# A change to a kernel

A Trainium2 kernel in raw Bass. Each change is traced through the code before it is run; then its result is given, and at the end why.

## The inputs

The reference program's inputs, by name, type and shape:

~~~text
L0_attn_x: float32 [2, 1024, 128]
L0_attn_norm_w: float32 [128]
L0_attn_Wq: float32 [128, 128]
L0_attn_Wk: float32 [128, 128]
L0_attn_Wv: float32 [128, 128]
L0_attn_Wqf: float32 [8, 16]
L0_attn_Wkf: float32 [8, 16]
L0_attn_Wout: float32 [256, 128]
L0_ffn_Wgate: float32 [128, 8]
L0_ffn_bgate: float32 [8]
L0_ffn_W1: float32 [8, 128, 256]
L0_ffn_b1: float32 [8, 256]
L0_ffn_W2: float32 [8, 128, 256]
L0_ffn_b2: float32 [8, 256]
L0_ffn_Wg: float32 [8, 256, 256]
L0_ffn_bg: float32 [8, 256]
L0_ffn_Wl: float32 [8, 256, 256]
L0_ffn_bl: float32 [8, 256]
L0_ffn_W3: float32 [8, 256, 128]
L0_ffn_b3: float32 [8, 128]
~~~

## The kernel

This version passes the check below. Parts that the changes do not touch are left out, as marked.

~~~python
from contextlib import ExitStack
import numpy as np
import concourse.bass as bass
from concourse import mybir
ALU = mybir.AluOpType
ACT = mybir.ActivationFunctionType
AX = mybir.AxisListType
F32 = mybir.dt.float32
BF16 = mybir.dt.bfloat16
B, T, D = 2, 1024, 128
H, HD = 16, 8
WINDOW = 64
CH = 128
NC = B * T // CH
GC = 4
NG = NC // GC
GT = GC * CH
UNITS = 4
UD = HD + 1
# ... lines 20 to 30 left out
E, F = 8, 256
# ... lines 32 to 34 left out
ROW = D + 2 * E
# ... lines 36 to 39 left out
def constants():
# ... lines 41 to 70 left out
    vals = np.zeros((CH, NC, 2, 2), np.float32)
# ... lines 72 to 85 left out
def build(nc, ins, con, out):
    with ExitStack() as ctx:
        sb = lambda n, s, d=F32: ctx.enter_context(nc.sbuf_tensor(n, s, d))
        sem = lambda n: ctx.enter_context(nc.semaphore(n))
# ... lines 90 to 117 left out
        h_tok = sb("h_tok", [CH, GC, D])
        hT = sb("hT", [D, WINDOW + N])
        kv_tok = sb("kv_tok", [CH, NC, 3, D])
        rest = sb("rest", [D, 3, GT])
        w12_ = sb("w12", [D, E * 2 * F])
        wgl_ = sb("wgl", [128, E * 2 * 2 * F])
# ... lines 124 to 154 left out
        vals = sb("vals", [CH, NC, 2, 2])
        before = sb("before", [128, 128], BF16)
        ones = sb("ones", [128, 128], BF16)
        count = sb("count", [128, E])
# ... lines 159 to 163 left out
        onehot = sb("onehot", [CH, 2, E])
        member = sb("member", [CH, E], BF16)
        egap = sb("egap", [CH, 1])
        wsum = sb("wsum", [CH, 1])
        parts2 = sb("parts2", [CH, 2, 2, E])
        place = sb("place", [CH, E])
        placed = sb("placed", [CH, 2, E])
        slotf = sb("slotf", [CH, 2])
        slot = sb("slot", [CH, 2, 2], mybir.dt.uint32)
        routed_row = sb("routed_row", [CH, 2, ROW])
# ... lines 174 to 183 left out
        w12 = w12_[:].rearrange("p (e f) -> p e f", e=E)
        wgl = wgl_[:].rearrange("p (e k f) -> p e k f", e=E, k=2)
        b3 = sb("b3", [128, E, D])
        w3 = sb("w3", [128, E, 2, D])
        biasT = sb("biasT", [128, E, 8])
        bcol = sb("bcol", [128, 4, 8])
        late0 = kv_tok[:].rearrange("p c w d -> p (c w d)")
        wb12 = late0[:, 0:8 * F].rearrange("p (a f) -> p a f", a=4)
        wbgl = late0[:, 8 * F:16 * F].rearrange("p (a k f) -> p a k f", a=2, k=2)
# ... lines 193 to 197 left out
        xin = sb("xin", [CH, 4, ROW])
        mweight = sb("mweight", [CH, 4])
        mrowid = sb("mrowid", [CH, 4], mybir.dt.uint32)
        res = [ks_[:].rearrange("p a w h t -> p (a w h t)").bitcast(F32)[:, 2048 * k:2048 * (k + 1)].rearrange("p (c d) -> p c d", c=NC) for k in range(2)]
# ... lines 202 to 207 stand in the diff
        still_ready = sem("still_ready")
        wstep, wstep_c = sem("wstep"), sem("wstep_c")
        mv_ready, ve_ready, pow_ready, rb_ready, h_ready = (sem(n) for n in ("mv_ready", "ve_ready", "pow_ready", "rb_ready", "h_ready"))
        hps_ready, hT_ready = sem("hps_ready"), sem("hT_ready")
        proj_ready, part0, rest1, part1, part2 = (sem(n) for n in ("proj_ready", "part0", "rest1", "part1", "part2"))
        kv_proj, kv_even, kv_odd = sem("kv_proj"), sem("kv_even"), sem("kv_odd")
# ... lines 214 to 220 left out
        t_out, t_cat, cat_copied, wout_ready = (sem(n) for n in ("t_out", "t_cat", "cat_copied", "wout_ready"))
        den_ready, rec_ready, att_ready = (sem(n) for n in ("den_ready", "rec_ready", "att_ready"))
        xaffine, xh_ready, x1_ready, st2_done, mv2_ready, ve2_ready, rstd2_ready, h2_ready = (
            sem(n) for n in ("xaffine", "xh_ready", "x1_ready", "st2_done", "mv2_ready", "ve2_ready", "rstd2_ready", "h2_ready"))
# ... lines 225 to 228 left out
        (r_logit, r_top, r_idx, r_idxf, r_oh, r_member, r_egap, r_ws, r_w, r_w2, r_tmp, r_row, r_place, r_placed, r_slotf, r_slot,
         r_count, pos_ready, staged, scattered) = tuple(sem(n) for n in (
             "r_logit", "r_top", "r_idx", "r_idxf", "r_oh", "r_member", "r_egap", "r_ws", "r_w", "r_w2", "r_tmp", "r_row", "r_place",
             "r_placed", "r_slotf", "r_slot", "r_count", "pos_ready", "staged")) + ([sem("scattered0"), sem("scattered1")],)
        tab, tail_ready, table_ready, padded, first_padded = sem("tab"), sem("tail_ready"), sem("table_ready"), sem("padded"), sem("first_padded")
        e_in = sem("e_in")
# ... lines 235 to 242 left out
        TX, X2, X1, G, L, Y = SQ, ST, A, (OUT0, OUT1), (KV, TR), PHI
        def slot32(tile, h):
            lo = 128 * (h // 4 % 2) + 32 * (h % 4)
            return tile[:, h // 8, lo:lo + 32]
        def values16(tile, lo, hi):
            return tile.rearrange("p a (r x) -> p a r x", r=2)[:, :, :, 0:128].rearrange("p a r (g f) -> p a r g f", f=32)[:, :, :, :, lo:hi]
        def folded(c):
            return c % (T // CH) != T // CH - 1, c - c // (T // CH)
        def run_steps(engine, step, places=()):
# ... lines 252 to 259 left out
            known = {}
            for j in range(-2, NT + 1):
                for d in places:
                    if 0 <= j + d < NT:
                        expert_of(j + d)
# ... lines 265 to 271 stand in the diff
        def part_of(g, t, part):
            if t == 1:
                return kp[:, part, bass.ds(g * GT + WINDOW, GT)]
# ... lines 275 to 280 stand in the diff
                row = engine.value_load(tail_i[0:1, e:e + 1], min_val=0, max_val=E * REGION - CH)
                engine.dma_start(routed[bass.ds(row, CH), :], padrows[:]).then_inc(padded, 16)
        block = ctx.enter_context(nc.Block())
        @block.sync
        def _(sp):
            for g in range(NG):
                sp.dma_start(x_all[:, g * GC:(g + 1) * GC], x_dram[:, g * GC:(g + 1) * GC]).then_inc(x_in[g], 16)
            for dst, src in ((wfeat[:, 0, :], ins["WqfT"]), (wfeat[:, 1, :], ins["WkfT"]), (blockdiag[:], con["blockdiag"]), (wqT[:], ins["WqT"])):
                sp.dma_start(dst, src).then_inc(f_in, 16)
# ... lines 290 to 294 left out
            for dst, name in ((minus_ident, "minus_ident"), (sums, "sums"), (epslin, "epslin")):
                sp.dma_start(dst[:].rearrange("r a f -> r (a f)") if name == "sums" else dst[:], con[name]).then_inc(c_in, 16)
            def router_in():
                for dst, name in ((iota8, "iota8"), (region0, "region0"), (vals[:].rearrange("p c k w -> p (c k w)"), "vals"), (before, "before"), (ones, "ones"),
                                  (padrows, "padrows"), (tiles, "tiles"), (count, "region0")):
                    sp.dma_start(dst[:], con[name]).then_inc(r_in, 16)
                sp.dma_start(wout[:, 0, :], ins["Wout"][0:D, :]).then_inc(r_in, 16)
                sp.dma_start(wout[:, 1, :], ins["Wout"][D:2 * D, :]).then_inc(r_in, 16)
                sp.dma_start(wgate[:], ins["Wgate"]).then_inc(r_in, 16)
                sp.dma_start(bgate[:], ins["bgate"].rearrange("(a e) -> a e", a=1).to_broadcast([128, E])).then_inc(r_in, 16)
            def write_parts(g):
                sp.wait_ge(part2, 3 * (g + 1))
                for p in range(3):
                    sp.dma_start(qa_parts[p, :, :, :, g * GT:(g + 1) * GT].rearrange("d a h t -> h d a t"),
                                 qa[:, :, p, g * GT:(g + 1) * GT]).then_inc(parts_out[g], 16)
                    lo = WINDOW + g * GT if g else 0
                    sp.dma_start(k_parts[2 - p, :, :, lo:WINDOW + (g + 1) * GT].rearrange("d h t -> h d t"),
                                 kp[:, p, lo:WINDOW + (g + 1) * GT]).then_inc(parts_out[g], 16)
# ... lines 313 to 316 left out
            def load_keys(c, p, w, landed):
                for s, qp, kpp, n in RUNS:
                    lo = c * CH + w * WINDOW
                    sp.dma_start(ks[HD * s:HD * (s + n), p, w],
                                 k_parts[kpp:kpp + n, :, :, lo:lo + CH].rearrange("s d h t -> (s d) h t")).then_inc(landed, 16)
# ... lines 322 to 337 left out
            sp.wait_ge(parts_out[0], 16 * WRITES)
            sp.wait_ge(s_in, 16 * 8)
            load_stack(0)
            write_parts(1)
            load_stack(1)
# ... lines 343 to 353 stand in the diff
                        sp.wait_ge(parts_out[g], 16 * WRITES)
# ... lines 355 to 362 stand in the diff
            def load_tile(j, k):
                if j >= 4:
                    sp.wait_ge(tx_ready, j - 3)
                    sp.wait_ge(meta_copied, j - 3)
                if j < E:
# ... lines 368 to 371 left out
                if j >= E:
# ... lines 373 to 375 left out
                    sp.dma_start(wb12[:, k, :], w12[:, bass.ds(e, 1), :].rearrange("p a f -> p (a f)")).then_inc(wb12_in[k], 16)
            for j in range(4):
                load_tile(j, j)
            sp.wait_ge(e_in, 16 * N_E)
# ... lines 380 to 389 left out
            for g in range(NG):
                sp.dma_start(res[0][:, g * GC:(g + 1) * GC], half_of_results(0)[:, g * GC:(g + 1) * GC]).then_inc(res_in[g], 16)
            for g in range(NG):
                sp.wait_ge(out_sum, g + 1)
                sp.dma_start(out.rearrange("b (c p) d -> p (b c) d", p=CH)[:, g * GC:(g + 1) * GC], x_all[:, g * GC:(g + 1) * GC]).then_inc(done, 16)
            sp.wait_ge(done, 16 * NG)
        @block.tensor
        def _(pe):
            mm = nc.tensor.matmul
            def keep_running(times, cols):
                for _ in range(times):
                    mm(ps[:, PHI, 0:cols], still[:, 0:128], still[:, 0:cols], start=True, stop=True)
            def weights_folded():
                pe.wait_ge(f_in, 16 * N_F)
                mm(ps[:, KV, 0:D], wfeat[:, 0, :], wfeat[:, 1, :], start=True, stop=True).then_inc(wstep, 1)
                pe.wait_ge(wstep_c, 1)
                mm(ps[:, PHI, 0:D], wqT[:], mblk[:], start=True, stop=True).then_inc(wstep, 1)
            def transposes(g):
                pe.wait_ge(h_ready, g + 1)
                if not isinstance(g, int) or g:
                    pe.wait_ge(hT_ready, g)
                for cc in range(GC):
                    t = nc.tensor.transpose(ps[:, TR, cc * CH:(cc + 1) * CH], h_tok[:, cc, :], ident[:])
                t.then_inc(hps_ready, 1)
            def group(g, last):
                pe.wait_ge(hT_ready, g + 1)
                if not g:
                    pe.wait_ge(w_in, 16 * N_W)
                for t, w in enumerate((wq[:], wkv[:, 0, :], wa[:])):
                    if not isinstance(g, int) or g:
                        pe.wait_ge(rest1, 3 * (g - 1) + t + 1)
                    if not g and t == 2:
                        weights_folded()
                        pe.wait_ge(wstep_c, 2)
                    mm(ps[:, SQ + t, :], w, hT[:, bass.ds(g * GT + WINDOW, GT)], start=True, stop=True).then_inc(proj_ready, 1)
# ... lines 425 to 433 stand in the diff
                       start=True, stop=True).then_inc(kv_proj, 1)
            pe.wait_ge(still_ready, 1)
            keep_running(18, 512)
            pe.wait_ge(i_in, 16)
# ... lines 438 to 440 left out
                group(g, g == NG - 1)
            pe.wait_ge(kv_even, NC // 2)
            pe.wait_ge(kv_odd, NC // 2)
            pe.wait_ge(rest1, 3 * NG)
# ... lines 445 to 452 stand in the diff
                    pe.wait_ge(r_in, 16 * N_R)
                if u == 0 and has[1]:
                    pe.wait_ge(evac_done, 2 * c)
                    if c < NC and folded(c - 1)[0]:
                        pe.wait_ge(state_done, folded(c - 1)[1] + 1)
                    if c > 1:
                        pe.wait_ge(x1_ready, c - 1)
                    if c > 2:
                        pe.wait_ge(r_logit, c - 2)
                    for k in range(2):
                        nc.tensor.transpose(ps[:, TR, k * CH:(k + 1) * CH], linT[:, 1 - p, k, :], ident[:])
                    for k in range(2):
                        t = nc.tensor.transpose(ps[:, TR, (2 + k) * CH:(3 + k) * CH], winT[:, 1 - p, k, :], ident[:])
                    t.then_inc(t_out, 1)
                if u == 1 and (has[1] or has[2]):
                    if has[1]:
                        pe.wait_ge(att_ready, c)
# ... lines 470 to 476 stand in the diff
                        for k in range(2):
                            t = nc.tensor.transpose(ps[:, TR, k * CH:(k + 1) * CH], att[:, k * H:(k + 1) * H].rearrange("p h d -> p (h d)"), ident[:])
                    if has[2]:
                        pe.wait_ge(h2_ready, c - 1)
                        t = nc.tensor.transpose(ps[:, TR, 2 * CH:3 * CH], h2[:, p, :], ident[:])
# ... lines 482 to 488 stand in the diff
                        t = mm(ps[:, TR, 384:384 + D], catT[:, 1, :], wout[:, 1, :], start=False, stop=True)
                    if has[2]:
# ... lines 491 to 498 stand in the diff
                    pe.wait_ge(keys0_in[p], (QUARTER + 16 * (1 - p)) * (i + 1))
                    pe.wait_ge(win_in[p], QUARTER * (i + 1))
                if not isinstance(n, int) or n:
                    pe.wait_ge(max_done, n)
                j, hf = u // 2, u % 2
                for hh in range(8):
                    h = 8 * hf + hh
                    r = WINDOW * (hh % 2)
                    t = mm(ps[r:r + WINDOW, SQ, (hh // 2) * CH:(hh // 2 + 1) * CH], qs[:, p, h, j * WINDOW:(j + 1) * WINDOW],
                           ks[:, p, j, h, :], start=True, stop=True)
                t.then_inc(sq_ready, 1)
            def linear_scores(n, u, p):
# ... lines 511 to 513 left out
                if not isinstance(n, int) or n:
                    pe.wait_ge(square_done, n)
                for g in range(4):
                    t = mm(ps[:, A, g * CH:(g + 1) * CH], ks[:, p, 1, 4 * u + g, :], as_[:, p, 4 * u + g, :], start=True, stop=True)
                t.then_inc(a_ready, 1)
                if u % 2 == 0:
                    if n:
                        pe.wait_ge(phisq_done, n // 2)
                    for r in range(2):
                        t = mm(ps[0:PR, PHI, :], sums[:, r, :], as_[:, p, 4 * (u + r):4 * (u + r) + 4, :], start=r == 0, stop=r == 1)
                    t.then_inc(phi_ready, 1)
            def chunk(c, p, i):
                later, kf = folded(c)
                for u in range(UNITS):
# ... lines 528 to 535 left out
                    if later and u == 3:
                        pe.wait_ge(state_t_ready, kf + 1)
                        if c:
                            pe.wait_ge(x1_ready, c)
                        if c > 1:
                            pe.wait_ge(r_logit, c - 1)
                        for a in range(2):
                            t = nc.tensor.transpose(ps[0:PR, TR, a * CH:(a + 1) * CH], state_t[:, a * PR:(a + 1) * PR], ident[:])
# ... lines 544 to 547 left out
                    for hh in range(8):
                        h = 8 * hf + hh
                        mm(ps[:, ST, hh * WINDOW:(hh + 1) * WINDOW], ks[:, p, j, h, :], qs[:, p, h, j * WINDOW:(j + 1) * WINDOW],
                           start=(hh == 0), stop=False, skip_group_check=True)
                    for pr in range(4):
                        for part in (mhigh, mlow):
                            t = mm(ps[:, ST, pr * CH:(pr + 1) * CH], part[:, u % 2, pr:pr + 1].to_broadcast([128, 128]), minus_ident[:],
# ... lines 555 to 562 left out
                    bank = OUT0 + pair % 2
                    if u % 2 == 0:
# ... lines 565 to 571 left out
                        for g in range(4):
                            t = mm(ps[32 * g:32 * g + 32, bank, 0:CH], state[:, c % 2, j, 32 * g:32 * g + 32], phiq[:, pair % 2, g, :],
# ... lines 574 to 576 left out
                    if later and u < 2:
# ... lines 578 to 581 left out
                        for r in range(2):
                            for g in range(4):
                                t = mm(ps[32 * g:32 * g + 32, KV, u * PR + r * FS:u * PR + (r + 1) * FS], slot32(v1[:, p, 1], 8 * u + 4 * r + g),
# ... lines 585 to 588 left out
                    for g in range(4):
                        mm(ps[32 * g:32 * g + 32, bank, 0:CH], slot32(v1[:, p, 1], 4 * u + g), amat[:, u % 2, g, :],
                           start=False, stop=True, skip_group_check=True)
                    pe.wait_ge(exp_done, n + 1)
                    for hh in range(8):
                        g, r = hh % 4, hh // 4
                        at = CH + hf * WINDOW
                        t = mm(ps[32 * g:32 * g + 32, bank, at:at + WINDOW], slot32(v1[:, p, j], 8 * hf + hh),
# ... lines 597 to 606 left out
            pe.wait_ge(x1_ready, NC)
            pe.wait_ge(r_count, NC)
            keep_running(30, 512)
            pe.wait_ge(e_in, 16 * N_E)
            def flat(ap):
                return ap.rearrange("p a f -> p (a f)")
            def step(j, k, turn, expert):
                on = lambda d: 0 <= j + d < NT
                half = lambda h: slice(h * 128, (h + 1) * 128)
                if j == -1:
                    keep_running(6, 128)
                if on(1):
                    q = (k + 1) % 2
                    w = w12[:, j + 1, :] if j + 1 < E else wb12[:, (k + 1) % 4, :]
# ... lines 621 to 625 left out
                    for h in range(2):
                        t = mm(ps[:, X2, half(h)], w[:, F + h * 128:F + (h + 1) * 128], xT[:, q, :], start=True, stop=True)
                    t.then_inc(x2_ready, 1)
                    for h in range(2):
                        t = mm(ps[:, X1, half(h)], w[:, half(h)], xT[:, q, :], start=True, stop=True)
                    t.then_inc(x1w_ready, 1)
                if on(-1):
# ... lines 633 to 636 left out
                    for h in range(2):
                        t = mm(ps[:, Y, 0:D], o[:, q, h, :], flat(w3[:, bass.ds(e, 1), h, :]), start=(h == 0), stop=(h == 1))
# ... lines 639 to 644 left out
                if on(0):
                    q = k % 2
                    w = wgl[:, j] if j < E else wbgl[:, q]
# ... lines 648 to 652 left out
                    for h in range(2):
                        for r in range(2):
                            t = mm(ps[:, G[h], 0:CH], w[:, r, half(h)], z[:, q, r, :], start=(r == 0), stop=(r == 1))
# ... lines 656 to 658 left out
                    for h in range(2):
                        for r in range(2):
                            t = mm(ps[:, L[h], 0:CH], w[:, r, F + h * 128:F + (h + 1) * 128], z[:, q, r, :],
# ... lines 662 to 665 left out
        def _(act):
            a_ = nc.scalar.activation
            act.dma_start(ident[:], con["ident"]).then_inc(i_in, 16)
            act.dma_start(norm_w[:], ins["norm_w"].rearrange("(d a) -> d a", a=1)).then_inc(n_in, 16)
            for dst, src in ((wq[:], ins["Wq"]), (wkv[:, 0, :], ins["Wk"]), (wkv[:, 1, :], ins["Wv"])):
                act.dma_start(dst, src).then_inc(w_in, 16)
            act.wait_ge(n_in, 16)
            def normed(g):
                act.wait_ge(hps_ready, g + 1)
                a_(hT[:, bass.ds(g * GT + WINDOW, GT)], ps[:, TR, :], ACT.Copy, scale=norm_w[:, 0:1]).then_inc(hT_ready, 1)
            def group(g, last):
                for t in range(3):
                    if not g and t == 2:
                        act.wait_ge(wstep, 2)
                        nc.scalar.mul(wa[:], ps[:, PHI, 0:D], 0.5).then_inc(wstep_c, 1)
                    act.wait_ge(proj_ready, 3 * g + t + 1)
                    a_(part_of(g, t, 0), ps[:, SQ + t, :], ACT.Copy, scale=float(HD) ** -0.5 if t == 0 else 1.0).then_inc(part0, 1)
                for t in range(3):
                    act.wait_ge(rest1, 3 * g + t + 1)
                    nc.scalar.copy(part_of(g, t, 1), rest[:, t, :]).then_inc(part1, 1)
                if not last:
# ... lines 687 to 693 stand in the diff
            def gap_exp(r):
                act.wait_ge(r_top, r + 1)
                a_(egap[:], top[:, 0:1], ACT.Exp, scale=-1.0, bias=top[:, 1:2]).then_inc(r_egap, 1)
            def post(c, u):
# ... lines 698 to 700 left out
                if u == 0 and has[1]:
                    if c > 1:
                        act.wait_ge(x1_ready, c - 1)
                    a_(xh[:], x_all[:, c - 1, :], ACT.Identity, scale=xscale[:, c - 1:c], bias=xbias[:, c - 1:c]).then_inc(xh_ready, 1)
                if u == 1 and (has[1] or has[2]):
                    lo, hi = (0 if has[1] else 2), (3 if has[2] else 2)
                    act.wait_ge(t_cat, c)
                    nc.scalar.copy(catT[:, lo:hi].rearrange("p k t -> p (k t)"), ps[:, TR, lo * CH:hi * CH]).then_inc(cat_copied, 1)
                if u == 3 and has[2] and c >= NC:
                    gap_exp(c - 2)
            def squares(n, u):
                act.wait_ge(a_ready, n + 1)
                if not isinstance(n, int) or n > 1:
                    act.wait_ge(out_ready, n - 1)
                a_(amat[:, u % 2].rearrange("p g t -> p (g t)"), ps[:, A, :], ACT.Square).then_inc(square_done, 1)
                if u % 2 == 0:
                    act.wait_ge(phi_ready, n // 2 + 1)
                    a_(phiq[:, n // 2 % 2].rearrange("p g t -> p (g t)"), ps[0:PR, PHI, :], ACT.Square).then_inc(phisq_done, 1)
            def chunk(c, p):
                later, kf = folded(c)
                for u in range(UNITS):
# ... lines 722 to 726 left out
                    a_(pmat[:, u % 2].rearrange("p g t -> p (g t)"), ps[:, ST, :], ACT.Exp).then_inc(exp_done, 1)
                    if later and u == 2:
# ... lines 729 to 731 left out
                        nc.scalar.copy(state_t[:], ps[:, KV, 0:2 * PR]).then_inc(state_t_ready, 1)
                    if later and u == 3:
# ... lines 734 to 736 left out
                        nc.scalar.copy(state[:, (c + 1) % 2].rearrange("p a x -> p (a x)"), ps[0:PR, TR, 0:2 * CH]).then_inc(state_done, 1)
                    if c < NC - 1 or u < 3:
                        squares(n + 1, (u + 1) % 4)
                    if u % 2:
                        bank, a = OUT0 + pair % 2, u // 2
# ... lines 742 to 744 left out
                        nc.scalar.copy(linT[:, p, a, :], ps[:, bank, 0:CH])
                        nc.scalar.copy(winT[:, p, :, a * WINDOW:(a + 1) * WINDOW],
                                       ps[:, bank, CH:2 * CH].rearrange("p (k t) -> p k t", k=2)).then_inc(evac_done, 1)
# ... lines 748 to 754 left out
            act.wait_ge(e_in, 16 * N_E)
            def step(j, k, turn, expert):
                on = lambda d: 0 <= j + d < NT
                half = lambda h: slice(h * 128, (h + 1) * 128)
# ... lines 759 to 764 left out
                if on(2):
# ... lines 766 to 768 left out
                    nc.scalar.copy(xT[:, k % 2, :], ps[:, TX, 0:CH]).then_inc(xT_copied, 1)
                if on(0):
# ... lines 771 to 773 left out
                    a_(b3w[:, k % 2, :], b3[:, bass.ds(expert(0), 1), :].rearrange("p a f -> p (a f)"), ACT.Copy,
# ... lines 775 to 783 left out
            for g in range(NG):
                act.dma_start(res[1][:, g * GC:(g + 1) * GC], half_of_results(1)[:, g * GC:(g + 1) * GC]).then_inc(res_in[g], 16)
        @block.vector
        def _(dve):
# ... lines 788 to 791 left out
            def statistics(g):
                at = slice(g * GC, (g + 1) * GC)
                dve.wait_ge(x_in[g], 16)
                for c in range(g * GC, (g + 1) * GC):
# ... lines 796 to 798 left out
                for c in range(g * GC, (g + 1) * GC):
# ... lines 800 to 802 left out
                v.tensor_scalar(vareps[:, 1, at], var[:, at], 1.0 + EPS_RMS, EPS_RMS * EPS_LN, ALU.mult, ALU.add).then_inc(ve_ready, 1)
            def residual_affine():
                dve.wait_ge(pow_ready, NG + 1)
                v.scalar_tensor_tensor(out=xbias[:], in0=mv[:, :, 0], scalar=-1.0, in1=rstd[:], op0=ALU.mult, op1=ALU.mult)
                v.tensor_scalar(xscale[:], rstd[:], 1.0, None, ALU.add).then_inc(xaffine, 1)
            def weights_masked():
                dve.wait_ge(f_in, 16 * N_F)
                dve.wait_ge(wstep, 1)
                v.tensor_tensor(mblk[:], ps[:, KV, 0:D], blockdiag[:], ALU.mult).then_inc(wstep_c, 1)
            def key_features(c, p):
                later, kf = folded(c)
                if c < 2:
                    dve.wait_ge(kv_even, (NC if c else GC) // 2)
                    dve.wait_ge(kv_odd, (NC if c else GC) // 2)
                if later:
# ... lines 818 to 820 left out
                    v.tensor_copy(u_tok[:, :, 1:UD].rearrange("p (a g r) d -> p a r g d", a=2, g=4),
                                  kv_tok[:, c, 0, :].rearrange("p (a r g d) -> p a r g d", a=2, r=2, g=4)).then_inc(us, 1)
                if later:
                    dve.wait_ge(us, kf * 2 + 1)
                    v.tensor_reduce(usum[:], u_tok[:], AX.X, ALU.add).then_inc(us, 1)
                    dve.wait_ge(us, kf * 2 + 2)
                    v.scalar_tensor_tensor(out=ut[:], in0=u_tok[:], scalar=2.0, in1=usum[:].to_broadcast([CH, H, UD]),
                                           op0=ALU.mult, op1=ALU.subtract).then_inc(ut_done, 1)
                    dve.wait_ge(ut_done, kf + 1)
                    v.tensor_tensor(phik[:, p, :, 0:UD], ut[:], u_tok[:], ALU.mult).then_inc(phik_ready, 1)
            def rows(g):
# ... lines 832 to 834 left out
                for cc in range(GC):
                    at = g * GC + cc
                    t = v.tensor_scalar(h_tok[:, cc, :], x_all[:, at, :], mv[:, at, 0:1], rboth[:, at:at + 1], ALU.subtract, ALU.mult)
                t.then_inc(h_ready, 1)
            def group(g, last):
                if not last:
                    rows(g + 1)
                for t in range(3):
# ... lines 843 to 845 left out
                    if t == 0 and g:
                        dve.wait_ge(part2, 3 * g)
                    v.scalar_tensor_tensor(out=rest[:, t, :], in0=ps[:, SQ + t, :], scalar=float(HD) ** -0.5 if t == 0 else 1.0,
                                           in1=part_of(g, t, 0), op0=ALU.mult, op1=ALU.subtract).then_inc(rest1, 1)
                dve.wait_ge(part1, 3 * g + 1)
# ... lines 851 to 857 stand in the diff
                statistics(g)
            dve.wait_ge(zeroed, 7)
            group(0, False)
            key_features(0, 0)
            for g in range(1, NG):
                group(g, g == NG - 1)
            residual_affine()
            dve.wait_ge(c_in, 16 * N_C)
            def weights_row(r):
                n, b = r + 1, r % 2
                dve.wait_ge(r_egap, n)
                v.tensor_scalar(wsum[:], egap[:], 1.0, None, ALU.add).then_inc(r_ws, 1)
                dve.wait_ge(r_ws, n)
                v.reciprocal(vals[:, r, 0, 0:1], wsum[:]).then_inc(r_w, 1)
                dve.wait_ge(r_w, n)
                v.tensor_tensor(vals[:, r, 1, 0:1], vals[:, r, 0, 0:1], egap[:], ALU.mult).then_inc(r_w2, 1)
                dve.wait_ge(r_w2, n)
                v.tensor_tensor(parts2[:], onehot[:].rearrange("p k (a e) -> p k a e", a=1).to_broadcast([CH, 2, 2, E]),
                                vals[:, r].to_broadcast([CH, 2, 2, E]), ALU.mult).then_inc(r_tmp, 1)
                dve.wait_ge(r_tmp, n)
# ... lines 878 to 889 stand in the diff
                v.tensor_reduce(slotf[:], placed[:], AX.X, ALU.add).then_inc(r_slotf, 1)
                dve.wait_ge(r_slotf, n)
                if r > 1:
                    dve.wait_ge(scattered[r % 2], 32 * (r // 2))
                v.tensor_copy(slot[:, r % 2, :], slotf[:]).then_inc(r_slot, 1)
            def post(c, u, p, i):
                if c == 1 and u == 0:
                    dve.wait_ge(r_in, 16 * N_R)
                has = [0 <= c - k < NC for k in range(4)]
                tr = ps[:, TR, :].rearrange("p (h f) -> p h f", f=16)
                z3 = zrec[:].rearrange("p (h a) -> p h a", a=1)
                if u == 0 and has[1]:
                    dve.wait_ge(t_out, c)
                    v.tensor_tensor(z3, tr[:, :, HD:UD], epslin[:].rearrange("p (h a) -> p h a", a=1), ALU.add).then_inc(den_ready, 1)
                    dve.wait_ge(den_ready, c)
                    v.reciprocal(zrec[:], zrec[:]).then_inc(rec_ready, 1)
                    dve.wait_ge(rec_ready, c)
                    if c > 1:
                        dve.wait_ge(t_cat, c - 1)
                    v.tensor_tensor(att[:], tr[:, :, 0:HD], zrec[:].to_broadcast([CH, 2 * H, HD]), ALU.mult).then_inc(att_ready, 1)
                if u == 0 and has[2]:
                    dve.wait_ge(rstd2_ready, c - 1)
                    if c > 3:
# ... lines 913 to 923 stand in the diff
                    dve.wait_ge(wout_ready, c)
                    if has[2]:
                        v.tensor_tensor(logit[:], ps[:, TR, 0:E], bgate[:], ALU.add).then_inc(r_logit, 1)
                    if has[1]:
                        dve.wait_ge(xh_ready, c)
                        v.tensor_tensor(xc, ps[:, TR, 384:384 + D], xh[:], ALU.add).then_inc(x1_ready, 1)
                    if has[2]:
                        dve.wait_ge(r_logit, n)
                        if c > 2:
                            dve.wait_ge(r_egap, n - 1)
                        v.max(top[:], logit[:]).then_inc(r_top, 1)
                    if has[1]:
                        dve.wait_ge(x1_ready, c)
# ... lines 937 to 948 left out
                    if has[1]:
                        dve.wait_ge(mv2_ready, c)
                        v.tensor_scalar(ve2[:], mv2[:, 1:2], EPS_LN, None, ALU.add).then_inc(ve2_ready, 1)
                    if has[2]:
                        dve.wait_ge(r_idxf, n)
                        if c > 2:
                            dve.wait_ge(r_placed, n - 1)
                            dve.wait_ge(r_row, n - 1)
                        v.tensor_tensor(onehot[:], iota8[:].rearrange("p (a e) -> p a e", a=1).to_broadcast([CH, 2, E]),
                                        topf[:].to_broadcast([CH, 2, E]), ALU.is_equal).then_inc(r_oh, 1)
                        dve.wait_ge(r_oh, n)
# ... lines 960 to 968 stand in the diff
                    dve.wait_ge(st_ready, n - 1)
                v.tensor_reduce(mrow[:, b], ps[:, SQ, :].rearrange("p (a k) -> p a k", k=CH), AX.X, ALU.max).then_inc(max_done, 1)
                dve.wait_ge(max_done, n + 1)
                v.tensor_tensor(mlow[:, b], mrow[:, b], mhigh[:, b], ALU.subtract).then_inc(mlow_ready, 1)
            def chunk(c, p, i):
# ... lines 974 to 993 left out
            dve.wait_ge(r_count, NC)
            v.scalar_tensor_tensor(out=tail_i[:], in0=region0[0:1, :], scalar=float(CH), in1=count[0:1, :],
                                   op0=ALU.add, op1=ALU.max).then_inc(tail_ready, 1)
            link(v.tensor_tensor(ntile[:], count[0:1, :], region0[0:1, :], ALU.subtract))
            link(v.tensor_scalar(ntile[:], ntile[:], -1.0, None, ALU.add))
# ... lines 999 to 1001 left out
            link(v.tensor_tensor_scan(ends[:], ntile[:], ntile[:], 0.0, ALU.add, ALU.bypass))
            link(v.tensor_tensor(tmpt[:, 0], ends[:, E - 1:E].to_broadcast([1, MORE]), tiles[:], ALU.min))
            t3 = lambda k: tmpt[:, k].rearrange("p (t a) -> p t a", a=1)
            e3 = lambda x: x.rearrange("p (a e) -> p a e", a=1).to_broadcast([1, MORE, E])
            link(v.tensor_tensor(cmp8[:, 0], t3(0).to_broadcast([1, MORE, E]), e3(ends[:]), ALU.is_ge))
            link(v.tensor_reduce(tmpt[:, 1], cmp8[:, 0], AX.X, ALU.add))
            link(v.tensor_tensor(cmp8[:, 1], cmp8[:, 0], e3(ntile[:]), ALU.mult))
            link(v.tensor_reduce(tmpt[:, 2], cmp8[:, 1], AX.X, ALU.add))
            link(v.tensor_tensor(tmpt[:, 0], tmpt[:, 0], tmpt[:, 2], ALU.subtract))
            link(v.tensor_scalar(tmpt[:, 0], tmpt[:, 0], float(CH), float(CH), ALU.mult, ALU.add))
            link(v.scalar_tensor_tensor(out=tmpt[:, 3], in0=tmpt[:, 1], scalar=float(REGION), in1=tmpt[:, 0], op0=ALU.mult, op1=ALU.add))
            link(v.tensor_scalar(table[:, 0, :], tmpt[:, 1], float(E - 1), None, ALU.min))
            v.tensor_scalar(table[:, 1, :], tmpt[:, 3], float(E * REGION), None, ALU.min).then_inc(table_ready, 1)
            dve.wait_ge(e_in, 16 * N_E)
            def flat(ap):
                return ap.rearrange("p a f -> p (a f)")
            def step(j, k, turn, expert):
                on = lambda d: 0 <= j + d < NT
                half = lambda h: slice(h * 128, (h + 1) * 128)
                if on(-1):
# ... lines 1022 to 1024 left out
                    for h in range(2):
                        dve.wait_ge(silu_done, 2 * (j - 1) + h + 1)
                        dve.wait_ge(l_ready, 2 * (j - 1) + h + 1)
                        v.scalar_tensor_tensor(out=o[:, q, h, :], in0=ps[:, L[h], 0:CH], scalar=bcol[:, m, 6 + h:7 + h], in1=sg[:, q, h, :],
                                               op0=ALU.add, op1=ALU.mult).then_inc(o_ready, 1)
                if on(1):
# ... lines 1031 to 1035 left out
                    for h in range(2):
                        dve.wait_ge(x2_added, 2 * (j + 1) + h + 1)
                        v.scalar_tensor_tensor(out=z[:, q, h, :], in0=ps[:, X1, half(h)], scalar=bcol[:, m, 2 + h:3 + h], in1=x2[:, q, h, :],
                                               op0=ALU.add, op1=ALU.mult).then_inc(z_ready, 1)
                if on(-1):
# ... lines 1041 to 1045 left out
                    v.scalar_tensor_tensor(out=yw[:, m, :], in0=ps[:, Y, 0:D], scalar=mweight[:, m:m + 1], in1=b3w[:, q, :],
                                           op0=ALU.mult, op1=ALU.add).then_inc(y_weighted, 1)
# ... lines 1048 to 1055 left out
                if on(2):
                    if j >= 2:
                        dve.wait_ge(silu_done, 2 * (j - 1))
                    v.tensor_copy(bcol[:, (k + 2) % 4, :], flat(biasT[:, bass.ds(expert(2), 1), :])).then_inc(bcol_ready, 1)
            run_steps(dve, step, (2,))
            for g in range(NG):
                at = slice(g * GC, (g + 1) * GC)
                dve.wait_ge(res_in[g], 32)
                v.tensor_tensor(res[0][:, at], res[0][:, at], res[1][:, at], ALU.add).then_inc(res_sum, 1)
                dve.wait_ge(res_sum, g + 1)
                v.tensor_tensor(x_all[:, at], x_all[:, at], res[0][:, at], ALU.add).then_inc(out_sum, 1)
        @block.gpsimd
        def _(pool):
# ... lines 1069 to 1074 left out
            for g in range(NG):
                at = slice(g * GC, (g + 1) * GC)
                pool.wait_ge(ve_ready, g + 1)
                q.tensor_tensor(rboth[:, at], vareps[:, 1, at], minus_half[:, at], ALU.pow).then_inc(pow_ready, 1)
# ... lines 1079 to 1082 left out
            for g in range(NG):
# ... lines 1084 to 1086 left out
                if g == 0:
                    q.tensor_scalar(vareps[:, 0, :], mv[:, :, 1], EPS_LN, None, ALU.add).then_inc(rb_ready, 1)
                    pool.wait_ge(rb_ready, 1)
                    q.tensor_tensor(rstd[:], vareps[:, 0, :], minus_half[:], ALU.pow).then_inc(pow_ready, 1)
            def cross_products(c, p, part):
                if part == 0:
                    pool.wait_ge(us, folded(c)[1] * 2 + 1)
                at = UD
                for dl in range(1, UD):
                    w = UD - dl
                    if (dl > 3) == part:
                        t = q.tensor_tensor(phik[:, p, :, at:at + w], u_tok[:, :, 0:w], u_tok[:, :, dl:UD], ALU.mult)
                    at += w
                if part:
                    t.then_inc(cross_ready, 1)
            def values(c, p):
                if c > 1:
                    pool.wait_ge(out_ready, UNITS * (c - 1))
                if c < 2:
                    pool.wait_ge(kv_even, (NC if c else GC) // 2)
                    pool.wait_ge(kv_odd, (NC if c else GC) // 2)
                for w in range(2):
                    t = q.tensor_copy(values16(v1[:, p, w], 0, HD), kv_tok[:, c, 2 - w, :].rearrange("p (a r g d) -> p a r g d", a=2, r=2, g=4))
                t.then_inc(v1_ready, 1)
            def scatter(b, k):
                q.indirect_dma_start(routed, bass.IndirectOffsetOnAxis(slot[:, b, k:k + 1], 0), routed_row[:, b, :], None).then_inc(scattered[b], 16)
            def stage(r):
                if r > 1:
                    pool.wait_ge(scattered[r % 2], 32 * (r // 2))
                pool.wait_ge(h2_ready, r + 1)
                q.tensor_copy(routed_row[:, r % 2, 0:D], h2[:, r % 2, :]).then_inc(staged, 1)
            def scatter_first(r):
                pool.wait_ge(r_slot, r + 1)
                pool.wait_ge(r_row, r + 1)
# ... lines 1121 to 1123 left out
                scatter(r % 2, 0)
            def post(c, u, p, i):
                has = [0 <= c - k < NC for k in range(4)]
                if u == 0 and 0 <= c - 4 < NC - 3:
                    scatter(p, 1)
                if u == 1 and has[3] and c - 3 < NC - 2:
                    stage(c - 3)
                if u == 3 and has[1]:
                    pool.wait_ge(ve2_ready, c)
# ... lines 1133 to 1140 stand in the diff
                    scatter(p, 1)
            def chunk(c, p, i):
                for u in range(UNITS):
                    n = c * UNITS + u
                    pool.wait_ge(square_done, n + 1)
# ... lines 1146 to 1165 left out
            pool.wait_ge(e_in, 16 * N_E)
            pool.wait_ge(v1_ready, NC)
            def step(j, k, turn, expert):
                if E <= j + 1 < NT:
                    if j + 1 >= E + 2:
                        pool.wait_ge(l_ready, 2 * j)
                    q.tensor_copy(wbgl[:, (k + 1) % 2].rearrange("p k f -> p (k f)"),
                                  wgl[:, bass.ds(expert(1), 1)].rearrange("p a k f -> p (a k f)")).then_inc(wbgl_ready, 1)
# ... lines 1174 to 1179 left out
_NAMES = {"x": "L0_attn_x", "norm_w": "L0_attn_norm_w", "Wq": "L0_attn_Wq", "Wk": "L0_attn_Wk", "Wv": "L0_attn_Wv", "Wout": "L0_attn_Wout",
          **{n: "L0_ffn_" + n for n in ("Wgate", "bgate", "W1", "W2", "Wg", "Wl", "W3", "b3")}}
def kernel(**inputs):
# ... lines 1183 to 1190 left out
    arrays["biasT"] = np.ascontiguousarray(np.transpose(biases, (3, 0, 1, 2)).reshape(128, E * 8))
    con = constants()
    nc = _bacc.Bacc("TRN2", target_bir_lowering=False, num_devices=1)
    feed, ins, cin = {}, {}, {}
    for group, aps, pre in ((arrays, ins, "in_"), (con, cin, "const_")):
# ... lines 1196 to 1199 left out
    build(nc, ins, cin, out)
    r = _run(nc, [feed], core_ids=[0])
    return r.results[0]["out"]
~~~

## The check

Each version is built for the chip and then run in the instruction-level simulator with its race detector on. The run must end, and the outputs must be finite and agree with the reference within bounds. A version can fail by a data race, a semaphore race, a deadlock, NaN or inf, wrong values, a read of memory that it has not written, or a refusal by the build. The simulator fills memory that was never written with NaN and refuses most reads of bytes that still belong to an earlier tile. The race detector takes semaphore waits and drains, with what follows from them, as order. Queue order serves between TensorE's matmuls and transposes, except in the row-tile case below; on another engine it does not order a compute instruction's write after an earlier compute instruction's read, whatever the distance. It also counts as data races, when nothing orders them, two engines on one PSUM bank and 32-partition quadrant, reads included; two matmuls from different row tiles of one tiling mode into one bank and quadrant; and two Pool instructions in which different Q7 cores both read or both write the same 16 partitions, the cores being counted from each operand's start partition. A wait on an engine's compute instruction covers its earlier compute instructions. Most reads of SBUF or PSUM bytes last written under another tensor's name are refused, padding included.

## Change 1, to the kernel above

~~~diff
--- before.py
+++ after.py
@@ -202,6 +202,7 @@
         ps = ctx.enter_context(nc.psum_tensor("ps", [128, 8, 512], F32))
         still = sb("still", [128, 512], BF16)
         SQ, ST, A, OUT0, OUT1, PHI, KV, TR = range(8)
+        KV_BANKS = (OUT0, OUT1, PHI, KV)
         i_in, n_in, w_in, f_in, c_in, r_in, s_in = (sem(n) for n in ("i_in", "n_in", "w_in", "f_in", "c_in", "r_in", "s_in"))
         x_in = [sem(f"x_in{g}") for g in range(NG)]
         zeroed = sem("zeroed")
@@ -265,7 +266,7 @@
                 step(j, j % 4, lambda d: (j + d) // 4, lambda d: expert_of(j + d))
                 known.pop(j - 3, None)
         x_dram = ins["x"].rearrange("b (c p) d -> p (b c) d", p=CH)
-        N_W, N_F, N_C, N_R, N_E = 3, 4, 3, 12, 10
+        N_W, N_F, N_C, N_R, N_E = 3, 4, 3, 12, 18
         WRITES = 6
         QUARTER = 16 * len(RUNS)
         split = lambda n: ins[n].rearrange("(a e) f -> a e f", a=1).to_broadcast([128, E, ins[n].shape[1]])
@@ -275,6 +276,8 @@
             return qa[:, t // 2, part, bass.ds(g * GT, GT)]
         def half_of_results(k):
             return results[k * N:(k + 1) * N, :].rearrange("(p c) d -> p c d", p=CH)
+        def positions_of(r):
+            return ps[:, TR if r < NC - 3 else ST, 384:384 + 2 * E]
         def pad_regions(engine):
             engine.wait_ge(tail_ready, 1)
             for e in range(E):
@@ -343,11 +346,13 @@
             sp.wait_ge(r_in, 16 * N_R)
             sp.dma_start(routed[0:E * REGION, :].rearrange("(e r) w -> r e w", e=E)[0:CH],
                          padrows[:].rearrange("p (a w) -> p a w", a=1).to_broadcast([CH, E, ROW])).then_inc(first_padded, 16)
-            pieces = [(w12[:, :, 0:F], ins["W1"].rearrange("e d f -> d e f"), e_in), (w12[:, :, F:], ins["W2"].rearrange("e d f -> d e f"), e_in)] + [
-                (wgl[:, :, k, lo:lo + F], ins[n][:, k * 128:(k + 1) * 128, :].rearrange("e d f -> d e f"), e_in)
-                for k in range(2) for lo, n in ((0, "Wg"), (F, "Wl"))] + [
-                (w3[:, :, k, :], ins["W3"][:, k * 128:(k + 1) * 128, :].rearrange("e d f -> d e f"), e_in) for k in range(2)] + [
-                (b3[:], split("b3"), e_in), (biasT[:], ins["biasT"].rearrange("p (e c) -> p e c", e=E), e_in)]
+            halves = (slice(0, E // 2), slice(E // 2, E))
+            pieces = [(w12[:, h, lo:lo + F], ins[n][h].rearrange("e d f -> d e f")) for lo, n in ((0, "W1"), (F, "W2")) for h in halves] + [
+                (wgl[:, h, k, lo:lo + F], ins[n][h, k * 128:(k + 1) * 128, :].rearrange("e d f -> d e f"))
+                for k in range(2) for lo, n in ((0, "Wg"), (F, "Wl")) for h in halves] + [
+                (w3[:, h, k, :], ins["W3"][h, k * 128:(k + 1) * 128, :].rearrange("e d f -> d e f")) for k in range(2) for h in halves] + [
+                (b3[:], split("b3")), (biasT[:], ins["biasT"].rearrange("p (e c) -> p e c", e=E))]
+            first = NC - len(pieces) // 2 - 1
             for c in range(2, NC):
                 if c == GC:
                     for g in range(1, NG):
@@ -355,8 +360,8 @@
                 load_stack(c)
                 if c < GC:
                     write_parts(c)
-                for dst, src, got in pieces[c - GC:c - GC + 1] if c >= GC else ():
-                    sp.dma_start(dst, src).then_inc(got, 16)
+                for dst, src in pieces[2 * (c - first):2 * (c - first) + 2] if c >= first else ():
+                    sp.dma_start(dst, src).then_inc(e_in, 16)
             sp.dma_start(routed[E * REGION:E * REGION + CH, :], padrows[:]).then_inc(padded, 16)
             for p in range(2):
                 sp.wait_ge(scattered[p], 16 * NC)
@@ -425,9 +430,9 @@
                 if not last:
                     transposes(g + 1)
                 for cc in range(GC):
-                    bank, lo = OUT0 + cc % 2, g * GT + cc * CH
-                    if not isinstance(g, int) or g or cc > 1:
-                        pe.wait_ge((kv_even, kv_odd)[cc % 2], (GC * g + cc) // 2)
+                    bank, lo = KV_BANKS[cc], g * GT + cc * CH
+                    if g:
+                        pe.wait_ge((kv_even, kv_odd)[cc % 2], (GC * (g - 1) + cc) // 2 + 1)
                     mm(ps[:, bank, 0:2 * D], hT[:, lo + WINDOW:lo + WINDOW + CH], wkv[:].rearrange("p a d -> p (a d)"),
                        start=True, stop=True)
                     mm(ps[:, bank, 2 * D:3 * D], hT[:, lo:lo + CH], wkv[:, 1, :],
@@ -445,8 +450,9 @@
             pe.wait_ge(c_in, 16 * N_C)
             def positions(r):
                 pe.wait_ge(r_member, r + 1)
-                mm(ps[:, TR, 384:384 + E], before[:], member[:], start=True, stop=True)
-                mm(ps[:, TR, 392:392 + E], ones[:], member[:], start=True, stop=True).then_inc(pos_ready, 1)
+                at = positions_of(r)
+                mm(at[:, 0:E], before[:], member[:], start=True, stop=True)
+                mm(at[:, E:2 * E], ones[:], member[:], start=True, stop=True).then_inc(pos_ready, 1)
             def post(c, u, p):
                 has = [0 <= c - k < NC for k in range(4)]
                 if c == 1 and u == 0:
@@ -470,7 +476,6 @@
                     else:
                         pe.wait_ge(x1_ready, NC)
                         pe.wait_ge(r_logit, c - 2)
-                        pe.wait_ge(r_count, c - 2)
                     if has[3] and c - 3 < NC - 2:
                         positions(c - 3)
                     if has[1]:
@@ -482,7 +487,7 @@
                     t.then_inc(t_cat, 1)
                 if u == 2 and (has[1] or has[2]):
                     pe.wait_ge(cat_copied, c)
-                    if has[3] and c - 3 < NC - 2:
+                    if has[3] and c < NC:
                         pe.wait_ge(r_count, c - 2)
                     if has[1]:
                         mm(ps[:, TR, 384:384 + D], catT[:, 0, :], wout[:, 0, :], start=True, stop=False)
@@ -491,8 +496,7 @@
                         t = mm(ps[:, TR, 0:E], catT[:, 2, :], wgate[:], start=True, stop=True)
                     t.then_inc(wout_ready, 1)
                 if u == 3 and has[2] and c >= NC:
-                    if has[1]:
-                        pe.wait_ge(x1_ready, c)
+                    pe.wait_ge(r_count, c - 2)
                     positions(c - 2)
             def window_scores(n, u, p, i):
                 if u == 0:
@@ -687,7 +691,7 @@
                     normed(g + 1)
                 for cc in range(0, GC, 2):
                     act.wait_ge(kv_proj, g * GC + cc + 1)
-                    nc.scalar.copy(kv_tok[:, g * GC + cc].rearrange("p w d -> p (w d)"), ps[:, OUT0, 0:3 * D]).then_inc(kv_even, 1)
+                    nc.scalar.copy(kv_tok[:, g * GC + cc].rearrange("p w d -> p (w d)"), ps[:, KV_BANKS[cc], 0:3 * D]).then_inc(kv_even, 1)
             normed(0)
             for g in range(NG):
                 group(g, g == NG - 1)
@@ -851,7 +855,7 @@
                 v.tensor_tensor(part_of(g, 0, 2), rest[:, 0, :], part_of(g, 0, 1), ALU.subtract).then_inc(part2, 1)
                 for cc in range(1, GC, 2):
                     dve.wait_ge(kv_proj, g * GC + cc + 1)
-                    v.tensor_copy(kv_tok[:, g * GC + cc].rearrange("p w d -> p (w d)"), ps[:, OUT1, 0:3 * D]).then_inc(kv_odd, 1)
+                    v.tensor_copy(kv_tok[:, g * GC + cc].rearrange("p w d -> p (w d)"), ps[:, KV_BANKS[cc], 0:3 * D]).then_inc(kv_odd, 1)
             statistics(0)
             rows(0)
             for g in range(1, NG):
@@ -878,12 +882,36 @@
                 if r > 1:
                     dve.wait_ge(scattered[b], 32 * (r // 2))
                 v.tensor_tensor(routed_row[:, b, D:].rearrange("p (w e) -> p w e", w=2), parts2[:, 0], parts2[:, 1], ALU.add).then_inc(r_row, 1)
+            def places_and_row(r):
+                n, b = r + 1, r % 2
+                dve.wait_ge(pos_ready, n)
+                v.tensor_tensor(place[:], positions_of(r)[:, 0:E], count[:], ALU.add).then_inc(r_place, 1)
+                dve.wait_ge(r_egap, n)
+                v.tensor_scalar(wsum[:], egap[:], 1.0, None, ALU.add).then_inc(r_ws, 1)
+                dve.wait_ge(r_place, n)
+                v.tensor_tensor(placed[:], onehot[:], place[:].rearrange("p (a e) -> p a e", a=1).to_broadcast([CH, 2, E]),
+                                ALU.mult).then_inc(r_placed, 1)
+                dve.wait_ge(r_ws, n)
+                v.reciprocal(vals[:, r, 0, 0:1], wsum[:]).then_inc(r_w, 1)
+                dve.wait_ge(r_placed, n)
+                v.tensor_reduce(slotf[:], placed[:], AX.X, ALU.add).then_inc(r_slotf, 1)
+                dve.wait_ge(r_w, n)
+                v.tensor_tensor(vals[:, r, 1, 0:1], vals[:, r, 0, 0:1], egap[:], ALU.mult).then_inc(r_w2, 1)
+                dve.wait_ge(r_slotf, n)
+                dve.wait_ge(scattered[b], 32 * (r // 2))
+                v.tensor_copy(slot[:, b, :], slotf[:]).then_inc(r_slot, 1)
+                dve.wait_ge(r_w2, n)
+                v.tensor_tensor(parts2[:], onehot[:].rearrange("p k (a e) -> p k a e", a=1).to_broadcast([CH, 2, 2, E]),
+                                vals[:, r].to_broadcast([CH, 2, 2, E]), ALU.mult).then_inc(r_tmp, 1)
+                v.tensor_tensor(count[:], positions_of(r)[:, E:2 * E], count[:], ALU.add).then_inc(r_count, 1)
+                dve.wait_ge(r_tmp, n)
+                v.tensor_tensor(routed_row[:, b, D:].rearrange("p (w e) -> p w e", w=2), parts2[:, 0], parts2[:, 1], ALU.add).then_inc(r_row, 1)
             def places(r):
                 n = r + 1
                 dve.wait_ge(pos_ready, n)
-                v.tensor_tensor(place[:], ps[:, TR, 384:384 + E], count[:], ALU.add).then_inc(r_place, 1)
+                v.tensor_tensor(place[:], positions_of(r)[:, 0:E], count[:], ALU.add).then_inc(r_place, 1)
                 dve.wait_ge(r_place, n)
-                v.tensor_tensor(count[:], ps[:, TR, 392:392 + E], count[:], ALU.add).then_inc(r_count, 1)
+                v.tensor_tensor(count[:], positions_of(r)[:, E:2 * E], count[:], ALU.add).then_inc(r_count, 1)
                 v.tensor_tensor(placed[:], onehot[:], place[:].rearrange("p (a e) -> p a e", a=1).to_broadcast([CH, 2, E]),
                                 ALU.mult).then_inc(r_placed, 1)
                 dve.wait_ge(r_placed, n)
@@ -913,11 +941,16 @@
                         dve.wait_ge(staged, c - 3)
                     v.tensor_scalar(h2[:, p, :], x_all[:, c - 2, :], mv2[:, 0:1], rstd2[:, 0:1],
                                     ALU.subtract, ALU.mult).then_inc(h2_ready, 1)
-                if u == 0 and has[3] and c - 3 < NC - 2:
+                if u == 0 and has[3] and c < NC:
                     weights_row(c - 3)
+                if u == 0 and c == NC + 1:
+                    places_and_row(c - 3)
                 if u == 1 and has[3] and c - 3 < NC - 2:
-                    dve.wait_ge(cat_copied, c)
+                    if c < NC:
+                        dve.wait_ge(cat_copied, c)
                     places(c - 3)
+                    if c == NC:
+                        weights_row(c - 3)
                 if u == 2 and (has[1] or has[2]):
                     n = c - 1
                     xc = x_all[:, c - 1, :] if has[1] else None
@@ -960,9 +993,8 @@
                         if c > 2:
                             dve.wait_ge(pos_ready, n - 1)
                         v.tensor_tensor(member[:], onehot[:, 0], onehot[:, 1], ALU.add).then_inc(r_member, 1)
-                if u == 3 and has[2] and c >= NC:
-                    places(c - 2)
-                    weights_row(c - 2)
+                if u == 3 and c == NC + 1:
+                    places_and_row(c - 2)
             def maxima(n, b):
                 dve.wait_ge(sq_ready, n + 1)
                 if n > 1:
@@ -1133,8 +1165,8 @@
                     q.tensor_tensor(rstd2[:], ve2[:], minus_half[:, 0:1], ALU.pow).then_inc(rstd2_ready, 1)
                 if u == (2 if c == NC else 3) and has[3] and c - 3 < NC - 2:
                     scatter_first(c - 3)
-                    if c == NC:
-                        scatter(1 - p, 1)
+                if u == 3 and c == NC:
+                    scatter(1 - p, 1)
                 if u == 3 and has[2] and c >= NC:
                     stage(c - 2)
                     scatter_first(c - 2)
~~~

### Trace

1. Hunks in order.
- `KV_BANKS = (OUT0, OUT1, PHI, KV)`: banks 3, 4, 5, 6.
- `N_E` goes from 10 to 18.
- `positions_of(r)`: bank TR for r < 13, else ST, columns 384:400.
- SP: the weight loads are split into expert halves, all on `e_in`, issued from `first`.
- PE `group`: k/v products use four banks, with new waits on `kv_even`/`kv_odd`.
- PE `positions`: uses the new address.
- PE `post`: the `r_count` wait in the u == 1 else branch goes. The u == 2 wait narrows to c < NC. At u == 3, `x1_ready` is replaced by `r_count`.
- ACT and DVE k/v copies read the new banks.
- DVE: new `places_and_row`. `places` uses the new address. The u == 0, 1 and 3 dispatch changes.
- Pool: the second scatter of r = 13 moves from u = 2 to u = 3.

2. Loads. W1/W2 give 4 pieces, wgl 2·2·2 = 8, w3 4, then b3 and biasT, which makes 18 = `N_E`. `first` = 16 − 9 − 1 = 6. At c = 6 the slice is [0:2], at c = 10 it is [8:10], at c = 14 it is [16:18], and at c = 15 it is empty. All 18 are issued, so `e_in` reaches 288, which is what every printed wait asks. Destination `w12[:, h, lo:lo + F]` is [128, 4, 256] and its source [128, 4, 256]. The two halves cover experts 0:4 and 4:8. Could a load land earlier than before, on bytes still in use? W1 moves from c = 4 to 6, wgl from 6 to 8, w3 from 10 to 12, b3 from 12 to 14. Each is later.

3. Four k/v banks, g = 0. No bank wait is made. Is PHI or KV still being read? `weights_folded` writes KV, which DVE reads in `weights_masked` before its `wstep_c` increment. It then writes PHI, which ACT reads in `nc.scalar.mul(wa[:], ps[:, PHI, 0:D], 0.5).then_inc(wstep_c, 1)`. PE makes `pe.wait_ge(wstep_c, 2)` before the t == 2 product, ahead of the cc loop. ACT increments only after `wstep` 2, which PE issues after `wstep_c` 1, so each count has one meaning. The `keep_running` writes to PHI are earlier PE instructions.

4. g ≥ 1. The wait is (4(g−1)+cc)//2 + 1. For g = 1: cc 0 → even 1, cc 1 → odd 1, cc 2 → even 2, cc 3 → odd 2. Those are exactly the copies of chunks 0, 1, 2, 3 that read the same banks. For g = 3: 5, 5, 6, 6, chunks 8 to 11. ACT reads `KV_BANKS[0]` and `[2]`, DVE `[1]` and `[3]`, each after `kv_proj` g·4+cc+1. Two readers never share a bank, and the columns end at 384. Attention's later use of PHI, KV, OUT0 and OUT1 follows `pe.wait_ge(kv_even, NC // 2)` and the odd one. PE lines 438–440 are left out and are not guessed at.

5. Which r goes where? PE u == 1 runs r = 0..13 (c = 3..16), and u == 3 runs r = 14 (c = 16) and 15 (c = 17). So ST takes r = 13, 14, 15. Does anything still read ST when `positions(13)` writes it? ACT's last Exp is n = 63, and PE waits `exp_done` n + 1 = 64 inside chunk 15, u = 3, before c = 16. Closed. The two matmuls write disjoint columns of a 400-wide span, and neither accumulates, so clearing the bits does no harm.

6. ST rewrite. `positions(14)` needs DVE to have finished r = 13: `pe.wait_ge(r_count, c - 2)` = 14, incremented in `places(13)` after the `place` read. `positions(15)` waits 15, from `places_and_row(14)`. The MoE phase uses ST as X2 after `pe.wait_ge(r_count, NC)`. DVE's reads of ST for r = 15 come no later than that increment.

7. TR with removed waits. At c = 16, u = 2, Wout writes TR 384:512. The last TR positions are r = 12 (c = 15, u = 1), and PE waits `r_count` 13 at c = 15, u = 2. At c = 17, u = 1 the h2 transpose follows `x1_ready` NC and `r_logit` 15, the remaining DVE readers of TR. ACT's catT read was waited by `cat_copied` 16. At c = 16 DVE drops `cat_copied` in u == 1, where ACT reads TR, but `places(13)` reads ST: separate banks.

8. Dispatch of DVE. `weights_row` runs r = 0..12 at u = 0 (c = 3..15), then r = 13 at c = 16, u = 1, after `places(13)`. `places_and_row(14)` is at c = 17, u = 0, and `(15)` at c = 17, u = 3. Every r has one place and one row.

9. Hazards inside `places_and_row(14)`, since DVE queue order does not cover a write after a read.
- `place`: r = 13's reader was waited by `r_placed` 14.
- `count` read: `pos_ready` 15 follows PE's `r_count` 14.
- `wsum`: `r_w` 14 was waited in `weights_row(13)`.
- `placed`: `r_slotf` 14 was waited.
- `slotf`: its reader, the slot copy of r = 13, precedes `weights_row(13)`, whose waited increments cover it.
- `slot` and `routed_row`: `scattered[0]` 32·7 = 224, the seven even records.
- `parts2`: the onehot step at c = 16 waited `r_row` n − 1 = 14.
- `count` write: after `r_place` 15.
- The final row waits `r_tmp`.

Within the step, the other reads after writes carry their own wait (`r_place`, `r_ws`, `r_placed`, `r_w`, `r_w2`, `r_slotf`).

10. r = 15. The `slotf` reader of r = 14 is covered by the waited `r_tmp` 15. The `parts2` reader is covered by onehot's `r_row` 15, which is incremented at c = 17, u = 0, ahead of it. `onehot` also waits `r_placed` 15, likewise earlier. `scattered[1]` 224 needs r = 13's second scatter.

11. `egap` is a single buffer. `gap_exp(14)` on ACT waits only `r_top` 15. Could it overwrite what `weights_row(13)` still reads? `v.max` for r = 14 is at c = 16, u = 2, after `weights_row(13)` at u = 1, and a wait on it covers earlier DVE instructions. For `gap_exp(15)`, `r_top` 16 follows `places_and_row(14)`. Holds.

12. Deadlock. Pool at c = 16, u = 3 makes rstd2 (`rstd2_ready` 16), then issues `scatter(1 - p, 1)` (buffer 1, r = 13), `stage(14)`, and blocks in `scatter_first(14)` on `r_slot` 15 and `r_row` 15. DVE gives these at c = 17, u = 0. Before them it needs `rstd2_ready` 16, `staged` 14 (pool c = 16, u = 1), `pos_ready` 15, `r_egap` 15 and `scattered[0]` 224 (r = 12's second scatter, pool c = 16, u = 0). All precede the block. PE's `positions(14)` needs `r_member` 15 from DVE c = 16. `places_and_row(15)` needs `scattered[1]` 224, already issued, and `pos_ready` 16, which needs `r_count` 15. No cycle. `scatter(1 - p, 1)` still follows r = 13's `scatter_first` at u = 2.

13. Legality. The `positions_of` slices are [128, 8] fp32. Each DVE add takes one PSUM operand with `count` in SBUF. Pool touches no PSUM. `halves`, `first` and `KV_BANKS` are defined before use.

14. Weighing. No fault appears on the printed lines. The riskiest new access is `positions(13)` and `(14)` writing ST, closed by `pe.wait_ge(exp_done, n + 1)` and `pe.wait_ge(r_count, c - 2)`. Left-out lines, such as PE 438–440, carry the remaining doubt. The forecast is that the version passes.

Verdict before the run: it passes the check (chance of passing: 87 in 100).

### Result

The version passed the check. It also gave the right result on a Trainium2 chip.

## Why change 1 passed

A near version failed with a data race:

~~~text
PsumBankConflict: PSUM bank conflict (core 0): DVE READ(ps) and the earlier PE WRITE(ps) both use PSUM bank 7, partitions 0-31, and nothing orders them: the earlier instruction is PE instruction #3283 and engine DVE is only synchronized with PE instructions through #3280.
Prior Instruction I-5749 :  PE Matmult wait:S[h2_ready]>=15 out=[dt.float32@ps_set+3840:[[4096, 128], [1, 128]]] in=[dt.float32@ident_set:[[128, 128], [1, 128]], dt.float32@h2_set:[[256, 128], [1, 128]]] start_tensor_calc=True stop_tensor_calc=True is_transpose=True tile_size=(128, 128) tile_position=(0, 0)  update:S[t_cat]++1
[cut]
~~~

From that version to this one:

~~~diff
--- before.py
+++ after.py
@@ -278,5 +278,5 @@
             return results[k * N:(k + 1) * N, :].rearrange("(p c) d -> p c d", p=CH)
         def positions_of(r):
-            return ps[:, TR if r < NC - 2 else ST, 384:384 + 2 * E]
+            return ps[:, TR if r < NC - 3 else ST, 384:384 + 2 * E]
         def pad_regions(engine):
             engine.wait_ge(tail_ready, 1)
@@ -488,5 +488,5 @@
                 if u == 2 and (has[1] or has[2]):
                     pe.wait_ge(cat_copied, c)
-                    if has[3] and c - 3 < NC - 2:
+                    if has[3] and c < NC:
                         pe.wait_ge(r_count, c - 2)
                     if has[1]:
@@ -497,6 +497,5 @@
                     t.then_inc(wout_ready, 1)
                 if u == 3 and has[2] and c >= NC:
-                    if c > NC:
-                        pe.wait_ge(r_count, c - 2)
+                    pe.wait_ge(r_count, c - 2)
                     positions(c - 2)
             def window_scores(n, u, p, i):
~~~

The tightest place is DVE at c = 16, u = 1. The change skips `dve.wait_ge(cat_copied, c)` there, because the wait now stands under `if c < NC:`. `places(13)` is then ordered after PE only by `pos_ready`, which the second position matmul raises before PE goes on to `nc.tensor.transpose(ps[:, TR, 2 * CH:3 * CH], h2[:, p, :], ident[:])`.

`TR if r < NC - 3 else ST` keeps this right: 13 is not below 13, so DVE reads bank 1 while the transpose fills bank 7.

The near version had `NC - 2`, so r = 13 stayed in TR. Its message names bank 7, a write at element 3840 = 7·512 + 256 (TR column 256), `h2_ready` ≥ 15 (c = 16) and `t_cat`: that same transpose. The DVE read is cut off; it is likely one of the two PSUM reads in `places(13)`, and #3280 likely the matmul that raises `pos_ready`.

The rule comes from the message and the PSUM page of the Trainium skill: two engines on one bank and quadrant need an order, even at disjoint columns. Before the change, `cat_copied` 16 supplied it through `t_cat` and ACT's copy.

The trace in hindsight. The forecast was right. Step 7 decided it: it sets DVE's dropped `cat_copied` wait against `places(13)` reading ST, "separate banks". It names ACT's read of TR there; the near version's message shows PE's transpose as the other party, and the bank change answers both.

Step 5 is false in "a 400-wide span": `384:384 + 2 * E` is 16 columns, ending at 400. The conclusion does not depend on it.

Step 5's `exp_done` 64 takes n = 63 from a loop partly left out, step 12's "buffer 1" takes p as the parity of c, and step 4 left PE's lines 438–440 open. The pass settles these doubts for the check; the right result on the chip adds that the output held there.

To carry over. When a change removes a reader's wait on a later stage, list what the other engines still put into that reader's PSUM bank after the remaining wait, at disjoint columns too, and check for the boundary index that the data really sits in another bank.
